# A change to a kernel

A Trainium2 kernel in raw Bass. Each change is traced through the code before it is run; then its result is given, and at the end why.

## The kernel

This version passes the check below. Parts that the changes do not touch are left out, as marked.

~~~python
from contextlib import ExitStack
import numpy as np
import concourse.bass as bass
from concourse import mybir
F32 = mybir.dt.float32
F32R = mybir.dt.float32r
I32 = mybir.dt.int32
ALU = mybir.AluOpType
ACT = mybir.ActivationFunctionType
AX_X = mybir.AxisListType.X
P = 128
TB = 512
NT = TB // P
SLOTS = 128
TOPK = 8
SEL = 64
# ... lines 17 to 20 left out
def build(nc, x, proj_w, ew, router, lam_in, g_in, b_in, out, batches, seq, experts):
    D = x.shape[1]
    KC = D // P
    FF = ew.shape[3] * 4 // (KC * 2)
    FC = FF // P
    NTOK = batches * seq
    NB = NTOK // TB
    assert seq == 2 * TB and KC == 8 and experts == (NB - 1) * EPB + 1 and experts <= SEL
    PW = ew.shape[3]
    PK = KC // 4
    assert PW == PK * 2 * FF == FC * (D // 2)
    XW = D + SEL
    HT = 2 * TB * batches
    NPJ = 4 * KC
    RN = 1.0 / D
    ctx = ExitStack()
    with ctx:
        sem_of = {}
        def sem(name):
            sem_of[name] = ctx.enter_context(nc.semaphore(name))
            return sem_of[name]
# ... lines 42 to 45 left out
        def place(name, shape, dt, at=None):
            size = int(np.prod(shape[1:])) * 4
            if at is None:
                at = top[0]
                top[0] += size
            assert at + size <= slab_bytes, (name, at, size)
            t = nc.alloc_sbuf_tensor_at(name, shape, dt, offset=slab_at + at, align_bytes=4)
            return t
        ident = place("ident", [P, P], F32)
# ... lines 55 to 58 left out
        keep = place("keep", [P, NB], F32)
        carry = place("carry", [P, KC], F32)
        start = place("start", [P, KC], F32)
        idx = place("idx", [P, SEL], I32)
        g_idx = place("g_idx", [P, 1], I32)
        s_idx = place("s_idx", [P, 1], I32)
        w_tab = place("w_tab", [P, SEL], F32)
# ... lines 66 to 68 left out
        xT_hi = place("xT_hi", [P, KC, TB], F32R)
        xT_lo = place("xT_lo", [P, KC, TB], F32R)
        at_y = top[0]
        yb = place("yb", [P, KC, TB], F32)
        z_lo = place("z_lo", [P, KC, TB], F32R, at_y)
        at_g = top[0]
        gb = place("gb", [P, KC, TB], F32)
        z_hi = place("z_hi", [P, KC, TB], F32R, at_g)
# ... lines 77 to 79 left out
        st = place("st", [P, TB], F32)
        sq = place("sq", [P, TB], F32)
        y_sum = place("y_sum", [P, TB], F32)
        q_sum = place("q_sum", [P, TB], F32)
        tok6 = place("tok6", [P, NT, P], F32)
        tok6T = place("tok6T", [P, TB], F32R)
        ln6T = place("ln6T", [P, KC, P], F32R)
        xn = place("xn", [P, D], F32)
# ... lines 88 to 92 left out
        xg = place("xg", [P, XW], F32)
# ... lines 94 to 99 left out
        ys = place("ys", [P, D], F32)
        end_e = top[0]
        top[0] = at_e
        xt = place("xt", [P, 8, D], F32)
        keys = place("keys", [P, HT // 2], F32)
# ... lines 105 to 113 stand in the diff
        rep = place("rep", [P, NT, SEL], F32)
        mk = place("mk", [P, NT, 2 * SEL], F32)
        wt = place("wt", [P, 2, NT, SEL], F32)
        m8 = place("m8", [P, NT, 8], F32)
        bn = place("bn", [P, 2, NT, 2, 6], F32)
        mv = place("mv", [P, 2, NT, 2], F32)
        ve = place("ve", [P, NT], F32)
        rs = place("rs", [P, NT], F32)
        sm = place("sm", [P, 2, NT], F32)
        nmr = place("nmr", [P, NT], F32)
# ... lines 124 to 127 left out
        l1 = place("l1", [P, SLOTS], F32)
        l2 = place("l2", [SEL, 2 * SLOTS], F32)
        lf = place("lf", [SEL, SLOTS], F32)
        ka = place("ka", [P, SEL], I32)
        kb = place("kb", [P, SEL], I32)
        kc = place("kc", [P, SEL], I32)
        assert top[0] <= end_e, (top[0], end_e)
        psX = ctx.enter_context(nc.psum_tensor("psX", [P, 2, TB], F32))
        psH = ctx.enter_context(nc.psum_tensor("psH", [P, 2, TB], F32))
        psY = ctx.enter_context(nc.psum_tensor("psY", [P, 2, TB], F32))
        psA = ctx.enter_context(nc.psum_tensor("psA", [P, 2, TB], F32))
        chunks = lambda ps: ps[:, :, :].rearrange("p a (b c) -> p (a b) c", c=P)
        scratch = nc.dram_tensor("xn_scratch", (NTOK + P, XW), F32).ap()
        s_par = sem("s_par")
        s_const = sem("s_const")
        s_vconst = sem("s_vconst")
        s_lam = sem("s_lam")
        s_rhi, s_rlo = sem("s_rhi"), sem("s_rlo")
        s_xld = [sem(f"s_xld{u}") for u in range(8)]
        s_xst = [sem(f"s_xst{u}") for u in range(8)]
        s_wst = sem("s_wst")
        s_wtf = sem("s_wtf")
        s_spare = sem("s_spare")
        s_x0 = sem("s_x0")
        s_bn = sem("s_bn")
        s_nm = sem("s_nm")
        s_rs = sem("s_rs")
        s_xn = sem("s_xn")
# ... lines 156 to 167 stand in the diff
        s_ext = sem("s_ext")
        s_l1 = sem("s_l1")
        s_l2 = sem("s_l2")
        s_mrg = sem("s_mrg")
        s_lf = sem("s_lf")
# ... lines 173 to 190 left out
        s_lnT = sem("s_lnT")
        s_l6 = sem("s_l6")
# ... lines 193 to 229 left out
        def phases(eng, block):
            block(0, None, False)
            with eng.Fori(1, NB - 1) as j:
                block(j, EPB * (j - 1), False)
            block(NB - 1, EPB * (NB - 2), True)
        def each_qvg(eng, body):
            with eng.Fori(0, KC // 2) as mm:
                body(mm)
        def each_out(eng, last, body):
            if last:
                with eng.Fori(0, KC // 2 - 2) as mm:
                    body(mm, True, True)
                body(KC // 2 - 2, False, True)
                body(KC // 2 - 1, False, False)
# ... lines 244 to 249 stand in the diff
            eng.wait_ge(semaphore, value)
            eng.sem_inc(s_passed, 1)
        block = ctx.enter_context(nc.Block())
        @block.sync
        def _(sp):
            sp.sem_inc(s_wtf, 2)
            sp.dma_start(lam[:, :], lam_in).then_inc(s_par, 16)
            sp.dma_start(ln_g[:, :], g_in).then_inc(s_par, 16)
            sp.dma_start(ln_b[:, :], b_in).then_inc(s_par, 16)
            sp.dma_start(r_raw[:, :, :], router).then_inc(s_par, 16)
            def load_x(row, u):
# ... lines 261 to 298 stand in the diff
                sp.dma_start(pw_raw[:, slot, :, :].rearrange("p k c -> p (k c)"),
                             proj_w[row, :, :]).then_inc(s_pw[slot], 16)
            def load_piece(e, c, n_prev=None):
                if n_prev is not None:
                    sp.wait_ge(s_ewlo, n_prev)
                sp.dma_start(ew_raw[:, c % 3, :], ew[e, c, :, :]).then_inc(s_ew[c % 3], 16)
            def load_xn(row):
                sp.dma_start(xn[:, :], scratch[bass.ds(row, P), 0:D]).then_inc(s_xnl, 16)
            def load_rest(e):
                for c in range(3):
                    load_piece(e, 3 + c, PIECES * e + 1 + c)
            def load_first(e):
                for c in range(3):
# ... lines 312 to 333 stand in the diff
                if with_e:
                    load_rest(e0 + 5)
                    load_first(e0 + 6)
                else:
                    sp.wait_ge(s_l1, SLOTS // 8)
                    sp.dma_start(l2[:, SLOTS:2 * SLOTS], l1[SEL:2 * SEL, :]).then_inc(s_l2, 16)
                    for u in range(8):
                        sp.wait_ge(s_xst[u], 16 * (NB // 2))
                    sp.wait_ge(s_spare, 32)
                    load_xn(TB)
                def outp(mm, loads, splits):
                    if not last:
                        sp.wait_ge(s_xT, 4 * j + mm + 1)
                        load_xn((j + 1) * TB + (mm + 1) * P)
                    if with_e:
                        load_rest(e0 + 6 + mm)
                    for w in range(2, 4):
                        if loads:
                            load_proj(w % 2, 3 * KC + 2 * mm + w + 2, n2(j, mm, w) + 1)
                    if with_e and splits:
                        load_first(e0 + 7 + mm)
                each_out(sp, last, outp)
                if not with_e:
                    sp.wait_ge(s_ix, 5)
                    for u in range(8):
                        sp.wait_ge(s_xst[u], 16 * (NB // 2))
# ... lines 360 to 363 left out
            phases(sp, run)
        @block.gpsimd
        def _(pool):
            pool.sem_inc(s_sum, 1)
# ... lines 368 to 382 stand in the diff
                pool.tensor_tensor(rs[:, :], ve[:, :], half[:, 0:NT], ALU.pow).then_inc(s_rs, 1)
            def gather(e):
                pool.tensor_copy(g_idx[:, :], idx[:, bass.ds(e, 1)]).then_inc(s_gi, 1)
                wait_alone(pool, s_gi, e + 1)
                pool.indirect_dma_start(xg[:, :], None, scratch,
                                        bass.IndirectOffsetOnAxis(ap=g_idx[:, 0:1], axis=0)
# ... lines 389 to 393 left out
            def scatter(e):
                pool.tensor_copy(s_idx[:, :], idx[:, bass.ds(e, 1)]).then_inc(s_sci, 1)
                pool.wait_ge(s_sci, e + 1)
                wait_alone(pool, s_ys, e + 1)
                pool.indirect_dma_start(out, bass.IndirectOffsetOnAxis(ap=s_idx[:, 0:1], axis=0),
                                        ys[:, :], None, compute_op=ALU.add).then_inc(s_sc, 16)
                pool.wait_ge(s_sc, 16 * (e + 1))
                pool.sem_inc(s_ysf, 1)
            def add_sums(j, mm, h):
# ... lines 403 to 405 left out
                pool.tensor_tensor(y_sum[:, :], y_sum[:, :], yb[:, 2 * mm + h, :], ALU.add)
                pool.tensor_tensor(q_sum[:, :], q_sum[:, :], sq[:, :], ALU.add).then_inc(s_sum, 1)
            def run(j, e0, last):
# ... lines 409 to 426 left out
                if with_e:
# ... lines 428 to 430 left out
                    pool.tensor_tensor(ew_lo[:, 1, :], ew_raw[:, 1, :], ew_hi[:, 1, :].bitcast(F32),
                                       ALU.subtract).then_inc(s_ewlo, 1)
                for m in range(KC - 1):
                    pool.wait_ge(s_zhi, KC * j + m + 1)
                    pool.tensor_tensor(z_lo[:, m, :], yb[:, m, :], z_hi[:, m, :].bitcast(F32),
                                       ALU.subtract).then_inc(s_zlo, 1)
# ... lines 437 to 443 stand in the diff
                        scatter(e0 + 5 + mm)
                    pool.wait_ge(s_go, 16 * j + 8 + 2 * mm + 2 + 2)
                    pool.dma_start(out[bass.ds(j * TB, TB), bass.ds(mm * 2 * P, 2 * P)]
                                   .rearrange("(t p) c -> p t c", p=P), ot[:, :, :],
                                   accum_op=ALU.add).then_inc(s_acc, 16)
                    pool.wait_ge(s_acc, 16 * (4 * j + mm + 1))
                    pool.sem_inc(s_otf, 1)
                each_out(pool, last, outp)
                if not with_e:
                    pool.wait_ge(s_ix, 5)
                    pool.wait_ge(s_wst, 16 * NB * NT)
                    for u in range(8):
                        pool.wait_ge(s_xst[u], 16 * (NB // 2))
                    gather(0)
            phases(pool, run)
            scatter(experts - 1)
        @block.scalar
        def _(act):
# ... lines 462 to 496 stand in the diff
                    act.wait_ge(s_pj, used)
                act.activation(pw_hi[:, slot, :, :], pw_raw[:, slot, :, :], ACT.Copy).then_inc(s_pwhi, 1)
            def piece_hi(e, c, used=True):
                act.wait_ge(s_ew[c % 3], 16 * (2 * e + c // 3 + 1))
                if used:
                    act.wait_ge(s_ewu, PIECES * e + c - 2)
                act.activation(ew_hi[:, c % 3, :], ew_raw[:, c % 3, :], ACT.Copy).then_inc(s_ewhi, 1)
            def silu_h(e):
                act.wait_ge(s_ewu, PIECES * e + 4)
                act.activation(sh[:, :], psH[:, 0, 0:FF], ACT.Silu).then_inc(s_si, 1)
            def hT_hi_of(e):
                act.wait_ge(s_hT, e + 1)
                act.activation(hT_hi[:, :, :].rearrange("p f c -> p (f c)"), psX[:, 0, 0:FF],
                               ACT.Copy).then_inc(s_hhi, 1)
            def y_out(e, part=None):
# ... lines 512 to 514 left out
                for h in range(2) if part is None else (part,):
                    wait_alone(act, s_ewu, PIECES * e + 5 + h)
                    o = act.activation(ys[:, h * TB:(h + 1) * TB], psY[:, h, :], ACT.Copy,
                                       scale=w_tab[:, bass.ds(e, 1)])
                if part != 0:
                    o.then_inc(s_ys, 1)
            def gT_hi_of(e):
                wait_alone(act, s_g, 16 * (e + 1))
                act.activation(w_tab[:, bass.ds(e, 1)], xg[:, bass.ds(e + D, 1)], ACT.Copy).then_inc(s_w, 1)
                act.wait_ge(s_gT, e + 1)
                act.activation(gT_hi[:, :, :], chunks(psX), ACT.Copy).then_inc(s_ghi, 1)
# ... lines 526 to 533 left out
            def gate(j, mm, h):
                act.wait_ge(s_pj, n1(j, mm, 3 * h + 2) + 1)
                act.activation(gb[:, 2 * mm + h, :], psA[:, h, :], ACT.Silu).then_inc(s_go, 1)
            def rows6(j):
                act.wait_ge(s_tT, j + 1)
                act.activation(tok6T[:, :], psA[:, 1, :], ACT.Copy).then_inc(s_t6, 1)
            def z_his(j, i):
                for m in (2 * i, 2 * i + 1):
                    act.wait_ge(s_z, 2 * KC * j + 4 * i + 3 + m % 2)
                    act.activation(z_hi[:, m, :], yb[:, m, :], ACT.Copy).then_inc(s_zhi, 1)
            def out_copy(j, mm, w):
                act.wait_ge(s_pj, n2(j, mm, w) + 1)
                if w == 0:
                    act.wait_ge(s_otf, 4 * j + mm + 1)
                for t in (2 * w, 2 * w + 1):
                    o = act.activation(ot[:, t, :], psA[:, w, (t % 2) * 2 * P:(t % 2 + 1) * 2 * P], ACT.Copy,
                                       scale=col[:, 4, t:t + 1])
# ... lines 551 to 556 stand in the diff
                    e = None if not with_e else e0 + mm
                    S = lambda a: proj_hi(None, a % 2, half1(j, mm, a), n1(j, mm, a) - 1)
                    S(2)
                    S(3)
# ... lines 561 to 599 left out
                def outp(mm, loads, splits):
# ... lines 601 to 603 left out
                    if not last:
                        act.wait_ge(s_xT, 4 * j + mm + 1)
                        act.activation(xT_hi[:, :, bass.ds(mm * P, P)], chunks(psH), ACT.Copy).then_inc(s_xhi, 1)
# ... lines 607 to 628 left out
                    hidden_part(0)
            phases(act, run)
            hT_hi_of(experts - 1)
            y_out(experts - 1)
# ... lines 633 to 640 stand in the diff
            dve.memset(half[:, :], -0.5)
            dve.memset(wt[:, :, :, :], 0.0)
            for b in range(NB):
                dve.memset(keep[:, b:b + 1], float(b % 2))
            dve.memset(mk[:, :, :], 0.0)
            dve.memset(tok6[:, :, :], 0.0)
            dve.memset(ln6[:, :, :], 0.0).then_inc(s_vconst, 1)
            dve.wait_ge(s_vconst, 1)
# ... lines 649 to 654 left out
            six = ln6[:, :, 0:6].rearrange("p k (i r) -> p i k r", r=3)
            hi = ln2_hi[:, :, :].bitcast(F32)
            for r in (0, 2):
# ... lines 658 to 695 stand in the diff
                o.then_inc(s_tk, 1)
                own(2)
                dve.tensor_tensor(shf[:, :, :], lg[:, :, :], m8[:, :, 0:1].to_broadcast([P, NT, SEL]),
                                  ALU.subtract).then_inc(s_shf, 1)
                for s in range(NT):
                    o = dve.match_replace(rep[:, s, 0:E], m8[:, s, :], lg[:, s, 0:E], NEG)
                o.then_inc(s_tk, 1)
                own(3)
                m = mk[:, :, (1 - h) * SEL:(1 - h) * SEL + E]
                dve.tensor_scalar(m, rep[:, :, 0:E], NEG, None, ALU.is_equal).then_inc(s_tk, 1)
                own(4)
                dve.wait_ge(s_ex, q + 1)
                w = wt[:, h, :, 0:E]
                dve.wait_ge(s_wtf, q + 1)
                dve.tensor_tensor(w, ex[:, :, 0:E], m, ALU.mult).then_inc(s_tk, 1)
                own(5)
                dve.tensor_reduce(sm[:, 0, :], w, AX_X, ALU.add).then_inc(s_tk, 1)
                own(6)
                dve.reciprocal(sm[:, 1, :], sm[:, 0, :]).then_inc(s_tk, 1)
                own(7)
                dve.tensor_tensor(w, w, sm[:, 1, :].unsqueeze(2).to_broadcast([P, NT, E]),
                                  ALU.mult).then_inc(s_wm, 1)
            def keys_of(pp):
                wait_alone(dve, s_mT, pp + 1)
                b = batches - 1 - pp
# ... lines 721 to 744 stand in the diff
                dve.wait_ge(s_pwhi, n + 1)
                dve.tensor_tensor(pw_lo[:, slot, :, :], pw_raw[:, slot, :, :], pw_hi[:, slot, :, :].bitcast(F32),
                                  ALU.subtract).then_inc(s_pwlo, 1)
            def piece_lo(e, c):
                dve.wait_ge(s_ewhi, PIECES * e + c + 1)
                dve.tensor_tensor(ew_lo[:, c % 3, :], ew_raw[:, c % 3, :], ew_hi[:, c % 3, :].bitcast(F32),
                                  ALU.subtract).then_inc(s_ewlo, 1)
            def hidden(e):
                dve.wait_ge(s_si, e + 1)
                dve.tensor_tensor(hh[:, :], psH[:, 1, 0:FF], sh[:, :], ALU.mult).then_inc(s_hh, 1)
# ... lines 755 to 758 left out
            def hT_lo_of(e):
                dve.wait_ge(s_hhi, e + 1)
                dve.tensor_tensor(hT_lo[:, :, :].rearrange("p f c -> p (f c)"), psX[:, 0, 0:FF],
                                  hT_hi[:, :, :].rearrange("p f c -> p (f c)").bitcast(F32),
                                  ALU.subtract).then_inc(s_hlo, 1)
            def gT_lo_of(e):
                dve.wait_ge(s_ghi, e + 1)
                dve.tensor_tensor(gT_lo[:, :, :], chunks(psX), gT_hi[:, :, :].bitcast(F32),
                                  ALU.subtract).then_inc(s_glo, 1)
            def scan(j, mm, h):
                m = 2 * mm + h
                dve.wait_ge(s_pj, n1(j, mm, 3 * h) + 1)
                dve.tensor_tensor_scan(st[:, :], lam[:, bass.ds(m, 1)].to_broadcast([P, TB]), psA[:, h, :],
                                       start[:, bass.ds(m, 1)], ALU.mult, ALU.add).then_inc(s_vq, 1)
            def times_q(j, mm, h):
# ... lines 774 to 776 left out
                dve.tensor_tensor(yb[:, m, :], psA[:, 1 - h, :], st[:, :], ALU.mult).then_inc(s_vq, 1)
                dve.tensor_copy(carry[:, bass.ds(m, 1)], st[:, TB - 1:TB]).then_inc(s_car, 1)
            def z_of(j, i):
                pair = (2 * i, 2 * i + 1)
                for m in pair:
                    dve.wait_ge(s_sh, KC * j + m + 1)
                    dve.scalar_tensor_tensor(yb[:, m, :], yb[:, m, :], ln_g[:, m:m + 1], psA[:, m % 2, :],
                                             ALU.mult, ALU.add).then_inc(s_z, 1)
                for m in pair:
                    dve.wait_ge(s_z, 2 * KC * j + 4 * i + 1 + m % 2)
                    dve.tensor_tensor(yb[:, m, :], yb[:, m, :], gb[:, m, :], ALU.mult).then_inc(s_z, 1)
            def token_var(j):
                own = lambda i: dve.wait_ge(s_col, CS * j + i)
                dve.wait_ge(s_smm, j + 1)
                dve.tensor_scalar(col[:, 0:2, :], psA[:, 0, 0:2 * NT].rearrange("p (i t) -> p i t", t=NT),
# ... lines 792 to 795 left out
                dve.tensor_tensor(col[:, 2, :], col[:, 1, :], col[:, 2, :], ALU.subtract).then_inc(s_col, 1)
                own(3)
                dve.tensor_scalar(col[:, 3, :], col[:, 2, :], 0.0, EPS, ALU.max, ALU.add).then_inc(s_col, 1)
            def token_six(j):
# ... lines 800 to 804 left out
                own(6)
                six = tok6[:, :, 0:6].rearrange("p t (i r) -> p i t r", r=3)
                hi = col_hi[:, :, :].bitcast(F32)
# ... lines 808 to 815 stand in the diff
                dve.tensor_scalar(start[:, :], carry[:, :], keep[:, bass.ds(j, 1)], None,
                                  ALU.mult).then_inc(s_st0, 1)
                wait_alone(dve, s_st0, j + 1)
                if not with_e:
                    dve.wait_ge(s_key, NB // 2)
                    dve.wait_ge(s_lam, 1)
# ... lines 822 to 851 stand in the diff
                token_var(j)
                if with_e:
                    e = e0 + 4
                    hT_lo_of(e)
                else:
                    dve.wait_ge(s_l1, SLOTS // 8)
                    dve.tensor_copy(l2[:, 0:SLOTS], l1[0:SEL, :]).then_inc(s_lf, 1)
# ... lines 859 to 873 left out
                dve.tensor_tensor(z_lo[:, KC - 1, :], yb[:, KC - 1, :], z_hi[:, KC - 1, :].bitcast(F32),
                                  ALU.subtract).then_inc(s_zlo7, 1)
                if with_e:
                    hidden_part(e + 1, c0=4)
                if not with_e:
                    dve.wait_ge(s_l2, 16)
                    dve.wait_ge(s_lf, 1)
                def outp(mm, loads, splits):
                    if with_e:
                        e = e0 + 5 + mm
# ... lines 884 to 890 stand in the diff
                        dve.tensor_tensor(xT_lo[:, :, c], chunks(psH), xT_hi[:, :, c].bitcast(F32),
                                          ALU.subtract).then_inc(s_xlo, 1)
                    if with_e:
# ... lines 894 to 903 left out
                if not with_e:
                    own = lambda i: dve.wait_ge(s_ix, i)
                    dve.wait_ge(s_lfT, 1)
                    dve.tensor_scalar(ka[:, :], psX[:, 0, 0:SEL], -1.0, float(2 * HT), ALU.mult,
                                      ALU.add).then_inc(s_ix, 1)
# ... lines 909 to 915 left out
                    dve.tensor_tensor(idx[:, 0:experts], kb[:, 0:experts], kc[:, 0:experts],
                                      ALU.add).then_inc(s_ix, 2)
# ... lines 918 to 923 left out
        @block.tensor
        def _(pe):
            def three(dst, l_hi, l_lo, r_hi_, r_lo_, first, last):
# ... lines 927 to 969 stand in the diff
                    o = three(psA[:, bank, :], pw_hi[:, slot, k, :], pw_lo[:, slot, k, :], hi[:, k, :],
                              lo[:, k, :], k == 0, k == KC - 1)
                o.then_inc(s_pj, 1)
            def qvg_proj(j, mm, a):
# ... lines 974 to 979 left out
                proj(n1(j, mm, a), a % 2, a % 2, xT_hi, xT_lo)
            def out_proj(j, mm, w, tiles=(0, 1)):
                if 0 not in tiles:
                    pass
                elif w == 0:
# ... lines 985 to 990 left out
                for t in tiles:
                    c = slice((2 * w + t) * P, (2 * w + t + 1) * P)
                    for k in range(KC):
# ... lines 994 to 997 left out
                        o = three(psA[:, w, t * 2 * P:(t + 1) * 2 * P], z_hi[:, k, c], z_lo[:, k, c],
# ... lines 999 to 1001 left out
            def gather_turn(e):
                pe.wait_ge(s_g, 16 * (e + 1))
                for k in range(KC):
                    o = pe.transpose(psX[:, k // 4, (k % 4) * P:(k % 4 + 1) * P], xg[:, k * P:(k + 1) * P],
                                     ident[:, :])
                o.then_inc(s_gT, 1)
            def hidden_mm(e, parts=range(4)):
                for c in parts:
# ... lines 1010 to 1012 left out
                    for kk in range(PK):
                        k = PK * c + kk
                        for w in range(2):
                            cols = slice((2 * kk + w) * FF, (2 * kk + w + 1) * FF)
                            o = three(psH[:, w, 0:FF], gT_hi[:, k, :], gT_lo[:, k, :], ew_hi[:, c % 3, cols],
                                      ew_lo[:, c % 3, cols], k == 0, k == KC - 1)
                    o.then_inc(s_ewu, 1)
            def hidden_turn(e):
                pe.wait_ge(s_hh, e + 1)
                for f in range(FC):
                    o = pe.transpose(psX[:, 0, f * P:(f + 1) * P], hh[:, f * P:(f + 1) * P], ident[:, :])
                o.then_inc(s_hT, 1)
            def output_mm(e, halves=range(2)):
                for h in halves:
# ... lines 1027 to 1030 left out
                    for f in range(FC):
                        cols = slice(f * TB, (f + 1) * TB)
                        o = three(psY[:, h, :], hT_hi[:, f, :], hT_lo[:, f, :], ew_hi[:, c % 3, cols],
                                  ew_lo[:, c % 3, cols], f == 0, f == FC - 1)
                    o.then_inc(s_ewu, 1)
            def token_sums(j):
# ... lines 1037 to 1039 left out
                for i, t in enumerate((y_sum, q_sum)):
                    for s in range(NT):
                        o = pe.matmul(psA[:, 0, i * NT + s:i * NT + s + 1], t[:, s * P:(s + 1) * P],
                                      ones[:, 0:1], start=True, stop=True)
                o.then_inc(s_smm, 1)
            def token_turn(j):
                pe.wait_ge(s_col, CS * j + 7)
                for t in range(NT):
                    o = pe.transpose(psA[:, 1, t * P:(t + 1) * P], tok6[:, t, :], ident[:, :])
                o.then_inc(s_tT, 1)
            def shifts(j, i):
                if i == 0:
                    pe.wait_ge(s_t6, j + 1)
                for m in (2 * i, 2 * i + 1):
                    if i > 0:
                        pe.wait_ge(s_z, 2 * KC * j + 4 * i - 3 + m % 2)
                    pe.matmul(psA[:, m % 2, :], ln6T[:, m, :], tok6T[:, :], start=True, stop=True
                              ).then_inc(s_sh, 1)
            def run(j, e0, last):
# ... lines 1059 to 1094 left out
                def outp(mm, loads, splits):
# ... lines 1096 to 1099 left out
                    if not last:
                        pe.wait_ge(s_xnl, 16 * (4 * j + mm + 1))
                        for k in range(KC):
                            o = pe.transpose(psH[:, k // 4, (k % 4) * P:(k % 4 + 1) * P],
                                             xn[:, k * P:(k + 1) * P], ident[:, :])
# ... lines 1105 to 1113 left out
                if not with_e:
                    pe.wait_ge(s_lf, 1 + SLOTS // 8)
                    pe.transpose(psX[:, 0, 0:SEL], lf[:, :], ident[0:SEL, 0:SEL]).then_inc(s_lfT, 1)
# ... lines 1117 to 1122 left out
def kernel(L0_attn_x, L0_attn_Wq, L0_attn_Wv, L0_attn_Wg, L0_attn_Wo, L0_attn_beta, L0_attn_ln_g,
# ... lines 1124 to 1126 left out
    B, S, D = L0_attn_x.shape
    E, F, _ = L0_ffn_w1.shape
    K, H = D // P, L0_attn_beta.shape[0]
    NB = B * S // TB
    cut = lambda w: np.asarray(w).reshape(K, P, K, P).transpose(2, 1, 0, 3)
    vqg = np.stack([cut(L0_attn_Wv), cut(L0_attn_Wq), cut(L0_attn_Wg)], axis=1).reshape(3 * K, P, K * P)
    steps = np.concatenate([vqg, cut(L0_attn_Wo).reshape(K, P, K * P)])
    steps = np.ascontiguousarray(np.concatenate([steps, steps[:4]]))
    up = np.stack([np.asarray(L0_ffn_w1), np.asarray(L0_ffn_v1)], axis=1)
    up = up.reshape(E, 2, F, 4, K // 4, P).transpose(0, 3, 5, 4, 1, 2).reshape(E, 4, P, -1)
    down = np.asarray(L0_ffn_w2).reshape(E, F // P, P, 2, D // 2).transpose(0, 3, 2, 1, 4).reshape(E, 2, P, -1)
# ... lines 1138 to 1153 left out
~~~

## The check

Each version is built for the chip and then run in the instruction-level simulator with its race detector on. The run must end, and the outputs must be finite and agree with the reference within bounds. A version can fail by a data race, a semaphore race, a deadlock, NaN or inf, wrong values, a read of memory that it has not written, or a refusal by the build. The simulator fills memory that was never written with NaN and refuses most reads of bytes that still belong to an earlier tile.

## Change 1, to the kernel above

~~~diff
--- before.py
+++ after.py
@@ -105,9 +105,8 @@
         key_base = place("key_base", [P, HT // 2], F32)
         key_iota = place("key_iota", [P, HT // 2], I32, top[0] - HT * 4)
         r_raw = place("r_raw", [P, KC, SEL], F32)
-        r_hi = place("r_hi", [P, KC, P], F32R)
-        r_lo = place("r_lo", [P, KC, P], F32R)
-        lgT = place("lgT", [SEL, TB], F32)
+        r_hl = place("r_hl", [P, KC, 2 * SEL], F32R)
+        lg_lo = place("lg_lo", [P, 2, NT, SEL], F32)
         lg = place("lg", [P, NT, SEL], F32)
         shf = place("shf", [P, NT, SEL], F32)
         ex = place("ex", [P, NT, SEL], F32)
@@ -156,12 +155,10 @@
         s_pT = sem("s_pT")
         s_phi, s_plo = sem("s_phi"), sem("s_plo")
         s_rt = sem("s_rt")
-        s_lgT = sem("s_lgT")
-        s_lt = sem("s_lt")
+        s_lgl = sem("s_lgl")
         s_shf = sem("s_shf")
         s_ex = sem("s_ex")
         s_tk = sem("s_tk")
-        s_mk = sem("s_mk")
         s_wm = sem("s_wm")
         s_mT = sem("s_mT")
         s_key = sem("s_key")
@@ -244,6 +241,12 @@
             else:
                 with eng.Fori(0, KC // 2) as mm:
                     body(mm, True, True)
+        def router_pairs(eng, pair):
+            pair(0, True, True)
+            if NB // 2 > 2:
+                with eng.Fori(1, NB // 2 - 1) as pp:
+                    pair(pp, False, True)
+            pair(NB // 2 - 1, False, False)
         def row_of(pp, h, s):
             return (NB - 1 - h) * TB + s * P - pp * (2 * TB)
         def wait_alone(eng, semaphore, value):
@@ -261,38 +264,33 @@
                 sp.dma_start(xt[:, u, :], x[bass.ds(row, P), :]).then_inc(s_xld[u], 16)
             for u in range(8):
                 load_x(row_of(0, u // NT, u % NT), u)
-            def copy_x(b):
-                sp.dma_start(out[bass.ds(b * TB, TB), :], x[bass.ds(b * TB, TB), :]).then_inc(s_x0, 16)
-            def router_pair(pp, more):
-                def store(h):
+            def copy_x(i):
+                sp.dma_start(out[bass.ds(i * P, P), :], x[bass.ds(i * P, P), :]).then_inc(s_x0, 16)
+            def store_w(pp, h, first=False):
+                if not first:
+                    sp.wait_ge(s_wst, 16 * NT * (2 * pp + h))
+                    sp.sem_inc(s_wtf, 1)
+                wait_alone(sp, s_wm, 2 * pp + h + 1)
+                for s in range(NT):
+                    sp.dma_start(scratch[bass.ds(row_of(pp, h, s), P), D:XW],
+                                 wt[:, h, s, :]).then_inc(s_wst, 16)
+            def router_pair(pp, first, more):
+                for h in range(2):
                     for s in range(NT):
                         u = NT * h + s
                         wait_alone(sp, s_xn, 8 * pp + u + 1)
                         sp.dma_start(scratch[bass.ds(row_of(pp, h, s), P), 0:D],
                                      xt[:, u, :]).then_inc(s_xst[u], 16)
-                def reload(h):
-                    for s in range(NT):
-                        u = NT * h + s
-                        sp.wait_ge(s_xst[u], 16 * (pp + 1))
-                        wait_alone(sp, s_pT, 8 * pp + u + 1)
-                        load_x(row_of(pp + 1, h, s), u)
-                def store_w(h):
-                    wait_alone(sp, s_wm, 2 * pp + h + 1)
-                    for s in range(NT):
-                        sp.dma_start(scratch[bass.ds(row_of(pp, h, s), P), D:XW],
-                                     wt[:, h, s, :]).then_inc(s_wst, 16)
-                    sp.wait_ge(s_wst, 16 * NT * (2 * pp + h + 1))
-                    sp.sem_inc(s_wtf, 1)
-                store(0)
-                store(1)
-                if more:
-                    reload(0)
-                copy_x(2 * pp)
-                store_w(0)
-                if more:
-                    reload(1)
-                copy_x(2 * pp + 1)
-                store_w(1)
+                    if more:
+                        for s in range(NT):
+                            u = NT * h + s
+                            sp.wait_ge(s_xst[u], 16 * (pp + 1))
+                            wait_alone(sp, s_pT, 8 * pp + u + 1)
+                            load_x(row_of(pp + 1, h, s), u)
+                    if h == 1:
+                        store_w(pp, 0, first)
+                    elif not first:
+                        store_w(pp - 1, 1)
             def load_proj(slot, row, n_prev=None):
                 if n_prev is not None:
                     sp.wait_ge(s_pwlo, n_prev)
@@ -312,22 +310,29 @@
                     load_piece(e, c, PIECES * e - 2 + c)
             load_proj(0, 0)
             load_proj(1, 1)
-            with sp.Fori(0, NB // 2 - 1) as pp:
-                router_pair(pp, True)
-            router_pair(NB // 2 - 1, False)
+            load_proj(0, 2, 1)
+            load_proj(1, 3, 2)
+            router_pairs(sp, router_pair)
+            store_w(NB // 2 - 1, 1)
             sp.dma_start(scratch[NTOK:NTOK + P, 0:D], xt[:, 0, :]).then_inc(s_spare, 16)
             sp.dma_start(scratch[NTOK:NTOK + P, D:XW], wt[:, 0, 0, :]).then_inc(s_spare, 16)
-            load_proj(0, 2, 1)
-            load_proj(1, 3, 2)
             def run(j, e0, last):
                 with_e = e0 is not None
                 def qvg(mm):
+                    per = NTOK // P // (KC // 2)
                     for a in range(2, 6):
                         load_proj(a % 2, 6 * mm + a + 2, n1(j, mm, a) + 1)
+                        if not with_e:
+                            copy_x(per * mm + a - 2)
                     if with_e:
                         load_rest(e0 + mm + 1)
                     for a in range(6, 8):
                         load_proj(a % 2, 6 * mm + a + 2, n1(j, mm, a) + 1)
+                        if not with_e:
+                            for i in range(a - 2, per - 1 if a == 6 else per):
+                                if a == 7 and i < per - 1:
+                                    continue
+                                copy_x(per * mm + i)
                     if with_e:
                         load_first(e0 + mm + 2)
                 each_qvg(sp, qvg)
@@ -368,15 +373,14 @@
             pool.sem_inc(s_otf, 1)
             pool.sem_inc(s_ysf, 1)
             pool.memset(ident[:, :], 0.0).then_inc(s_const, 1)
+            pool.wait_ge(s_const, 1)
+            pool.affine_select(out=ident[:, :], in_=ident[:, :], compare_op=ALU.not_equal, fill=1.0, base=0,
+                               pattern=[[-1, P]], channel_multiplier=1).then_inc(s_const, 1)
             for h in range(2):
-                pool.wait_ge(s_const, h + 1)
+                pool.wait_ge(s_const, h + 2)
                 pool.iota(key_iota[h * SEL:(h + 1) * SEL, :], pattern=[[-1, HT // 2]],
                           base=HT - h * (HT // 2), channel_multiplier=0).then_inc(s_const, 1)
-            pool.wait_ge(s_const, 3)
-            pool.affine_select(out=ident[:, :], in_=ident[:, :], compare_op=ALU.not_equal, fill=1.0, base=0,
-                               pattern=[[-1, P]], channel_multiplier=1).then_inc(s_const, 1)
             pool.wait_ge(s_const, 4)
-            pool.tensor_copy(key_base[:, :], key_iota[:, :]).then_inc(s_const, 1)
             pool.wait_ge(s_vconst, 1)
             with pool.Fori(0, NB) as qq:
                 pool.wait_ge(s_bn, 3 * qq + 3)
@@ -437,7 +441,7 @@
                 if with_e:
                     scatter(e0 + 4)
                 if not with_e:
-                    pool.wait_ge(s_x0, 16 * NB)
+                    pool.wait_ge(s_x0, 16 * (NTOK // P))
                 def outp(mm, loads, splits):
                     if with_e:
                         gather_next(e0 + 5 + mm)
@@ -462,35 +466,37 @@
             act.sem_inc(s_go, 2)
             act.wait_ge(s_par, 16 * N_PAR)
             act.activation(lam[:, :], lam[:, :], ACT.Sigmoid).then_inc(s_lam, 1)
-            act.wait_ge(s_vconst, 1)
-            act.activation(r_hi[:, :, 0:SEL], r_raw[:, :, :], ACT.Copy).then_inc(s_rhi, 1)
-            act.wait_ge(s_lnT, 1)
-            act.activation(ln6T[:, :, :], chunks(psX), ACT.Copy).then_inc(s_l6, 1)
-            def normalize(pp, h):
-                act.wait_ge(s_nm, 2 * pp + h + 1)
-                for s in range(NT):
-                    u = NT * h + s
-                    act.activation(xt[:, u, :], xt[:, u, :], ACT.Identity, bias=nmr[:, s:s + 1],
-                                   scale=rs[:, s:s + 1]).then_inc(s_xn, 1)
-            def router_block(pp, h, more=True):
-                q = 2 * pp + h
-                dst = (z_hi, xT_hi)[h]
-                for s in range(NT):
-                    act.wait_ge(s_pT, NT * q + s + 1)
-                    act.activation(dst[:, :, s * P:(s + 1) * P], chunks((psX, psH)[s % 2]),
-                                   ACT.Copy).then_inc(s_phi, 1)
-                if more:
-                    normalize(pp + h, 1 - h)
-                act.wait_ge(s_rt, q + 1)
-                act.activation(lgT[:, :], psA[0:SEL, 0, :], ACT.Copy).then_inc(s_lgT, 1)
-                act.wait_ge(s_shf, q + 1)
+            act.activation(r_hl[:, :, 0:SEL], r_raw[:, :, :], ACT.Copy).then_inc(s_rhi, 1)
+            def normalize(pp, h, s):
+                if s == 0:
+                    act.wait_ge(s_nm, 2 * pp + h + 1)
+                u = NT * h + s
+                act.activation(xt[:, u, :], xt[:, u, :], ACT.Identity, bias=nmr[:, s:s + 1],
+                               scale=rs[:, s:s + 1]).then_inc(s_xn, 1)
+            def exp_of(pp, h):
+                act.wait_ge(s_shf, 2 * pp + h + 1)
                 act.activation(ex[:, :, :], shf[:, :, :], ACT.Exp).then_inc(s_ex, 1)
-            normalize(0, 0)
-            with act.Fori(0, NB // 2 - 1) as pp:
-                router_block(pp, 0)
-                router_block(pp, 1)
-            router_block(NB // 2 - 1, 0)
-            router_block(NB // 2 - 1, 1, more=False)
+            def router_pair(pp, first, more):
+                for h in range(2):
+                    q = 2 * pp + h
+                    dst = (z_hi, xT_hi)[h]
+                    for s in range(NT):
+                        act.wait_ge(s_pT, NT * q + s + 1)
+                        act.activation(dst[:, :, s * P:(s + 1) * P], chunks((psX, psH)[s % 2]),
+                                       ACT.Copy).then_inc(s_phi, 1)
+                    act.wait_ge(s_rt, q + 1)
+                    act.activation(lg_lo[:, h, :, :], psA[:, h, :].rearrange("p (s e) -> p s e", e=2 * SEL)
+                                   [:, :, SEL:2 * SEL], ACT.Copy).then_inc(s_lgl, 1)
+                    nxt = h == 0 or more
+                    if nxt:
+                        normalize(pp + h, 1 - h, 0)
+                    if h == 1:
+                        exp_of(pp, 0)
+                    elif not first:
+                        exp_of(pp - 1, 1)
+                    if nxt:
+                        for s in range(1, NT):
+                            normalize(pp + h, 1 - h, s)
             def proj_hi(n, slot, hf, used):
                 act.wait_ge(s_pw[slot], 16 * (hf + 1))
                 if used is not None:
@@ -551,6 +557,12 @@
                 o.then_inc(s_go, 1)
             for n in range(2):
                 proj_hi(n, n, 0, None)
+            act.wait_ge(s_lnT, 1)
+            act.activation(ln6T[:, :, :], chunks(psX), ACT.Copy).then_inc(s_l6, 1)
+            for s in range(NT):
+                normalize(0, 0, s)
+            router_pairs(act, router_pair)
+            exp_of(NB // 2 - 1, 1)
             def run(j, e0, last):
                 with_e = e0 is not None
                 def qvg(mm):
@@ -633,8 +645,6 @@
         @block.vector
         def _(dve):
             dve.sem_inc(s_vq, 1)
-            dve.memset(r_hi[:, :, :].bitcast(F32), 0.0)
-            dve.memset(r_lo[:, :, :].bitcast(F32), 0.0)
             dve.memset(carry[:, :], 0.0).then_inc(s_car, 1)
             dve.memset(idx[:, :], 0)
             dve.memset(ones[:, :], 1.0)
@@ -658,38 +668,39 @@
                 dve.tensor_copy(six[:, :, :, r], hi)
             dve.tensor_tensor(six[:, :, :, 1], ln2[:, :, :], hi, ALU.subtract).then_inc(s_ln, 1)
             dve.wait_ge(s_rhi, 1)
-            dve.tensor_tensor(r_lo[:, :, 0:SEL], r_raw[:, :, :], r_hi[:, :, 0:SEL].bitcast(F32),
+            dve.tensor_tensor(r_hl[:, :, SEL:2 * SEL], r_raw[:, :, :], r_hl[:, :, 0:SEL].bitcast(F32),
                               ALU.subtract).then_inc(s_rlo, 1)
-            def norm_block(pp, h):
+            def stats_tile(pp, h, s):
+                dve.wait_ge(s_xld[NT * h + s], 16 * (pp + 1))
+                for i in range(2):
+                    o = dve.bn_stats(bn[:, h, s, i, :], xt[:, NT * h + s, i * TB:(i + 1) * TB])
+                if s == NT - 1:
+                    o.then_inc(s_bn, 1)
+            def stats_of(pp, h):
                 q = 2 * pp + h
-                for s in range(NT):
-                    dve.wait_ge(s_xld[NT * h + s], 16 * (pp + 1))
-                    for i in range(2):
-                        o = dve.bn_stats(bn[:, h, s, i, :], xt[:, NT * h + s, i * TB:(i + 1) * TB])
-                o.then_inc(s_bn, 1)
                 wait_alone(dve, s_bn, 3 * q + 1)
                 for s in range(NT):
                     o = dve.bn_aggr(mv[:, h, s, :], bn[:, h, s, :, :].rearrange("p a b -> p (a b)"))
                 o.then_inc(s_bn, 1)
                 dve.wait_ge(s_bn, 3 * q + 2)
                 dve.tensor_scalar(ve[:, :], mv[:, h, :, 1], EPS, None, ALU.add).then_inc(s_bn, 1)
-                dve.wait_ge(s_rs, q + 1)
+            def shift_of(pp, h):
+                dve.wait_ge(s_rs, 2 * pp + h + 1)
                 dve.scalar_tensor_tensor(nmr[:, :], mv[:, h, :, 0], -1.0, rs[:, :], ALU.mult,
                                          ALU.mult).then_inc(s_nm, 1)
-            def lows(pp, h):
+            def low(pp, h, s):
                 dst, hi = ((z_lo, z_hi), (xT_lo, xT_hi))[h]
-                for s in range(NT):
-                    dve.wait_ge(s_phi, NT * (2 * pp + h) + s + 1)
-                    c = slice(s * P, (s + 1) * P)
-                    dve.tensor_tensor(dst[:, :, c], chunks((psX, psH)[s % 2]), hi[:, :, c].bitcast(F32),
-                                      ALU.subtract).then_inc(s_plo, 1)
+                dve.wait_ge(s_phi, NT * (2 * pp + h) + s + 1)
+                c = slice(s * P, (s + 1) * P)
+                dve.tensor_tensor(dst[:, :, c], chunks((psX, psH)[s % 2]), hi[:, :, c].bitcast(F32),
+                                  ALU.subtract).then_inc(s_plo, 1)
             def top8_of(pp, h):
                 q = 2 * pp + h
                 E = experts
                 own = lambda i: dve.wait_ge(s_tk, TKS * q + i)
-                dve.wait_ge(s_lt, q + 1)
-                dve.tensor_copy(lg[:, :, :], psA[:, 1, 0:NT * SEL].rearrange("p (s e) -> p s e", e=SEL)
-                                ).then_inc(s_tk, 1)
+                dve.wait_ge(s_lgl, q + 1)
+                dve.tensor_tensor(lg[:, :, :], psA[:, h, :].rearrange("p (s e) -> p s e", e=2 * SEL)
+                                  [:, :, 0:SEL], lg_lo[:, h, :, :], ALU.add).then_inc(s_tk, 1)
                 wait_alone(dve, s_tk, TKS * q + 1)
                 for s in range(NT):
                     o = dve.max(m8[:, s, :], lg[:, s, 0:E])
@@ -721,24 +732,27 @@
                 view = lambda t: t[:, :].rearrange("p (s b) -> p s b", b=batches)[:, :, bass.ds(b, 1)]
                 dve.scalar_tensor_tensor(view(keys), psY[:, 0, :].unsqueeze(2), float(HT), view(key_base),
                                          ALU.mult, ALU.add).then_inc(s_key, 1)
-            def pair(pp, more):
-                lows(pp, 0)
-                norm_block(pp, 1)
-                top8_of(pp, 0)
-                lows(pp, 1)
-                if more:
-                    norm_block(pp + 1, 0)
-                top8_of(pp, 1)
-                keys_of(pp)
-            dve.wait_ge(s_const, 5)
-            norm_block(0, 0)
-            with dve.Fori(0, NB // 2 - 1) as pp:
-                pair(pp, True)
-            pair(NB // 2 - 1, False)
-            def extract(src, into, n, steps, copied):
+            def router_pair(pp, first, more):
+                for h in range(2):
+                    nxt = h == 0 or more
+                    for s in range(NT):
+                        low(pp, h, s)
+                        if nxt:
+                            stats_tile(pp + h, 1 - h, s)
+                    if nxt:
+                        stats_of(pp + h, 1 - h)
+                        shift_of(pp + h, 1 - h)
+                    if h == 1:
+                        if not first:
+                            keys_of(pp - 1)
+                        top8_of(pp, 0)
+                    elif not first:
+                        top8_of(pp - 1, 1)
+            def find8(src, into, n, steps, copied):
                 dve.max(top8[0:src.shape[0], :], src).then_inc(steps, 1)
                 dve.wait_ge(steps, 2 * n + 1)
                 dve.tensor_copy(into[:, bass.ds(n * 8, 8)], top8[0:src.shape[0], :]).then_inc(copied, 1)
+            def strike8(src, n, steps):
                 dve.match_replace(src, top8[0:src.shape[0], :], src, -1.0).then_inc(steps, 1)
                 wait_alone(dve, steps, 2 * n + 2)
             def proj_lo(n, slot):
@@ -808,8 +822,18 @@
                 for r in range(2):
                     dve.tensor_copy(six[:, :, :, r], hi)
                 dve.tensor_tensor(six[:, :, :, 2], col[:, 0:2, :], hi, ALU.subtract).then_inc(s_col, 1)
+            for s in range(NT):
+                stats_tile(0, 0, s)
+            stats_of(0, 0)
+            shift_of(0, 0)
             for n in range(2):
                 proj_lo(n, n)
+            dve.wait_ge(s_const, 4)
+            dve.tensor_copy(key_base[:, :], key_iota[:, :]).then_inc(s_vconst, 1)
+            dve.wait_ge(s_vconst, 2)
+            router_pairs(dve, router_pair)
+            top8_of(NB // 2 - 1, 1)
+            keys_of(NB // 2 - 1)
             def run(j, e0, last):
                 with_e = e0 is not None
                 dve.wait_ge(s_car, KC * j + 1)
@@ -822,30 +846,37 @@
                 def qvg(mm):
                     e = None if not with_e else e0 + mm
                     S = lambda a: proj_lo(n1(j, mm, a), a % 2)
-                    def round_(r):
+                    def find(r):
                         if not with_e:
-                            extract(keys[:, :], l1, 4 * mm + r, s_ext, s_l1)
-                    round_(0)
+                            find8(keys[:, :], l1, 4 * mm + r, s_ext, s_l1)
+                    def strike(r):
+                        if not with_e:
+                            strike8(keys[:, :], 4 * mm + r, s_ext)
                     scan(j, mm, 0)
                     S(2)
-                    round_(1)
+                    find(0)
                     times_q(j, mm, 0)
                     S(3)
+                    strike(0)
                     if with_e:
                         hT_lo_of(e)
                         piece_lo(e + 1, 0)
-                    round_(2)
                     S(4)
                     if with_e:
                         piece_lo(e + 1, 1)
                         piece_lo(e + 1, 2)
                         gT_lo_of(e + 1)
-                    round_(3)
+                    find(1)
+                    strike(1)
                     scan(j, mm, 1)
                     S(5)
+                    find(2)
                     times_q(j, mm, 1)
                     S(6)
+                    strike(2)
                     S(7)
+                    find(3)
+                    strike(3)
                     if with_e:
                         hidden_part(e + 1)
                 each_qvg(dve, qvg)
@@ -884,7 +915,8 @@
                         hT_lo_of(e)
                     else:
                         for r in range(4):
-                            extract(l2[:, :], lf, 4 * mm + r, s_mrg, s_lf)
+                            find8(l2[:, :], lf, 4 * mm + r, s_mrg, s_lf)
+                            strike8(l2[:, :], 4 * mm + r, s_mrg)
                     if not last:
                         dve.wait_ge(s_xhi, 4 * j + mm + 1)
                         c = bass.ds(mm * P, P)
@@ -927,43 +959,51 @@
                 pe.matmul(dst, l_hi, r_hi_, start=first, stop=False)
                 pe.matmul(dst, l_hi, r_lo_, start=False, stop=False)
                 return pe.matmul(dst, l_lo, r_hi_, start=False, stop=last)
-            pe.wait_ge(s_const, 5)
-            pe.wait_ge(s_vconst, 1)
-            pe.wait_ge(s_rlo, 1)
+            pe.wait_ge(s_const, 2)
             pe.wait_ge(s_ln, 3)
             for k in range(KC):
                 o = pe.transpose(psX[:, k // 4, (k % 4) * P:(k % 4 + 1) * P], ln6[:, k, :], ident[:, :])
             o.then_inc(s_lnT, 1)
             pe.wait_ge(s_l6, 1)
-            def router_block(pp, h):
+            pe.wait_ge(s_rlo, 1)
+            def turn_tile(pp, h, s):
                 q = 2 * pp + h
-                hi, lo = ((z_hi, z_lo), (xT_hi, xT_lo))[h]
-                for s in range(NT):
-                    pe.wait_ge(s_xn, NT * q + s + 1)
-                    if s >= 2:
-                        pe.wait_ge(s_plo, NT * q + s - 1)
-                    bank = (psX, psH)[s % 2]
-                    for k in range(KC):
-                        o = pe.transpose(bank[:, k // 4, (k % 4) * P:(k % 4 + 1) * P],
-                                         xt[:, NT * h + s, k * P:(k + 1) * P], ident[:, :])
-                    o.then_inc(s_pT, 1)
-                pe.wait_ge(s_plo, NT * q + NT)
+                pe.wait_ge(s_xn, NT * q + s + 1)
+                if s >= 2:
+                    pe.wait_ge(s_plo, NT * q + s - 1)
                 for k in range(KC):
-                    three(psA[:, 0, :], r_hi[:, k, :], r_lo[:, k, :], hi[:, k, :], lo[:, k, :], k == 0, False)
-                    o = pe.matmul(psA[:, 0, :], r_lo[:, k, :], lo[:, k, :], start=False, stop=k == KC - 1)
-                o.then_inc(s_rt, 1)
-                wait_alone(pe, s_lgT, q + 1)
-                for s in range(NT):
-                    o = pe.transpose(psA[:, 1, s * SEL:(s + 1) * SEL], lgT[:, s * P:(s + 1) * P],
-                                     ident[0:SEL, 0:SEL])
-                o.then_inc(s_lt, 1)
-            with pe.Fori(0, NB // 2) as pp:
-                router_block(pp, 0)
-                router_block(pp, 1)
+                    o = pe.transpose((psX, psH)[s % 2][:, k // 4, (k % 4) * P:(k % 4 + 1) * P],
+                                     xt[:, NT * h + s, k * P:(k + 1) * P], ident[:, :])
+                o.then_inc(s_pT, 1)
+            def logits(pp, h, s):
+                q = 2 * pp + h
+                pe.wait_ge(s_plo, NT * q + s + 1)
+                c = slice(s * P, (s + 1) * P)
+                for k in range(KC):
+                    for i, t in enumerate(((z_hi, z_lo), (xT_hi, xT_lo))[h]):
+                        o = pe.matmul(psA[:, h, s * 2 * SEL:(s + 1) * 2 * SEL], t[:, k, c], r_hl[:, k, :],
+                                      start=k == 0 and i == 0, stop=k == KC - 1 and i == 1)
+                if s == NT - 1:
+                    o.then_inc(s_rt, 1)
+            def masks_turn(pp):
                 pe.wait_ge(s_tk, TKS * (2 * pp + 1) + 4)
                 for s in range(NT):
                     o = pe.transpose(psY[:, 0, s * P:(s + 1) * P], mk[:, s, :], ident[:, :])
                 o.then_inc(s_mT, 1)
+            def router_pair(pp, first, more):
+                for h in range(2):
+                    turn_tile(pp, h, 0)
+                    turn_tile(pp, h, 1)
+                    logits(pp, h, 0)
+                    if h == 1 and not first:
+                        masks_turn(pp - 1)
+                    turn_tile(pp, h, 2)
+                    logits(pp, h, 1)
+                    turn_tile(pp, h, 3)
+                    logits(pp, h, 2)
+                    logits(pp, h, 3)
+            router_pairs(pe, router_pair)
+            masks_turn(NB // 2 - 1)
             def proj(n, bank, slot, hi, lo):
                 pe.wait_ge(s_pwlo, n + 1)
                 for k in range(KC):
~~~

### Trace

1. Hunks in order.
- Buffers: `r_hi`, `r_lo`, `lgT` go; `r_hl` [P,8,128] and `lg_lo` [P,2,4,64] come. Per partition 10240 B go and 6144 B come, so space shrinks.
- Semaphores: `s_lgT`, `s_lt`, `s_mk` go; `s_lgl` comes.
- `router_pairs` peels the first and last pair.
- Sync: stores, reloads and `store_w` are reordered; `s_wtf` is counted anew; `copy_x` moves into block 0 in 128-row pieces; two `load_proj` calls move ahead of the router.
- Pool: `s_const` is reordered and now ends at 4; the `s_x0` target is 16·NTOK/P.
- Scalar: `r_hl` high half, `lg_lo` copies, split `normalize`, delayed `exp_of`; `proj_hi(0,1)` moves early.
- Vector: stats interleave with lows, `top8_of` runs one block late, `key_base` is copied here, `find8`/`strike8` are split.
- Tensor: tokens become stationary, `psA` bank h holds the logits, `masks_turn` is delayed.

2. Constants. Pool: memset gives 1, affine_select 2, iotas wait for 2 and 3 and give 3 and 4. PE waits for 2, which is `ident` complete. Does PE lose `ones`? `s_ln` 3 comes from Vector after its memsets. `key_iota` starts at `top[0] - HT*4`; `keys` and `key_base` take HT·2 bytes each, so it aliases `keys`. Vector copies it after `s_const` 4 and waits for `s_vconst` 2 before any `keys_of`. Earlier waits for `s_vconst` ask only for 1, and the memset alone gives that.

3. `r_hl`. Scalar writes 0:64 after `s_par`; Vector writes 64:128 after `s_rhi`; PE waits for `s_rlo`. All 128 columns are written, so the removed memsets leave no hole.

4. Logits arithmetic. Per tile, `t[:, k, c]` (128×128) against `r_hl[:, k, :]` gives 128 columns at `s*128`, four tiles filling one 2 KiB bank exactly. High and low tokens accumulate together, so columns 0:64 are x·r_hi and 64:128 are x·r_lo. `lg` adds them: all four products remain. Does `start` of tile s+1 spoil tile s? The Trainium skill's PSUM page says `first_mm` clears bits over the bank, not data. Tile s has finished its group by then. The add has one PSUM input, which is legal.

5. `psA` reuse. Can PE begin q+2 in bank h while `top8_of(q)` reads it? `logits(q+2,0)` waits for `s_plo` 4(q+2)+1. Vector issues that low after the whole of block q+1, whose end contains `top8_of(q)`. The Scalar read precedes through `s_lgl`. `lg_lo[h]` is safe by the same chain. Scalar and Vector do not read one bank together, since Vector waits for `s_lgl`.

6. `psX`/`psH`. Tile 2 waits for plo 4q+1, tile 3 for 4q+2. Tiles 0 and 1 of the next block have no such wait, but PE has passed `logits(q,3)`, which waited for 4q+4. For q=0, `s_l6` covers `psX`. Scalar overwrites `z_hi`/`xT_hi` after `s_pT` of q+2; PE completes matmuls in order, so the q logits are done.

7. Norm buffers. Single `rs`, `nmr`, `ve`: does Pool overwrite `rs` for q+1 under `normalize(q)`? `s_bn` 3(q+1)+3 comes after `low(q,3)`, which waits for phi 4q+4, issued after all four normalizations of q and gated by `s_pT`, hence by `s_xn`. `nmr` follows the same line. `ve` is rewritten after `s_rs` of q was awaited in `shift_of`.

8. `wt` and `s_wtf`. Start 2. q=0 and q=1 need 1 and 2. `store_w` of q=1 waits for `s_wst` 64, then gives 3, which `top8_of` q=2 needs: the store of q=0 has landed. Generally `store_w(q)` gives q+2 after stores through q−1. With NB=8 the last `top8_of` needs 8; q=6 gives 8. The increment precedes the `s_wm` wait, so no circle forms.

9. Masks. `masks_turn(pp-1)` in (pp,1) waits for `s_tk` of `top8_of(pp-1,1)`, run at the end of Vector's (pp,0). `top8_of(pp,0)` rewrites `mk` only after `keys_of(pp-1)` waited for `s_mT`. `masks_turn(pp)` rewrites `psY` after the later top8's step 4, which follows `keys_of(pp-1)`.

10. Deadlock over a middle pair. Vector (pp,0) ends in `top8_of(pp-1,1)`, needing `exp_of(pp-1,1)` from Scalar (pp,0). That sits after `s_rt` 2pp+1 and `s_nm` of (pp,1). PE's (pp,0) has no mask wait, and Vector issued `shift_of(pp,1)` before top8. PE (pp,1) tile 1 needs a normalization after that exp, which needs only `s_shf` from the same top8. Stats of (pp+1,0) in Vector (pp,1) need reloads made by Sync in (pp,0) after `s_pT`. Stats of (pp+1,1) in (pp+1,0) need Sync (pp,1) reloads, which lie behind `store_w(pp-1,1)` and its `s_wm` 2pp, already met. First pair: the `first` tests drop all pp−1 terms on every engine. Last: q=7 top8, exp, masks, keys and store all follow the loop. The counts meet.

11. Early projection. Sync waits for `s_pwlo` 1 and 2 before router stores. Those come from Vector after `shift_of(0,0)`, which needs Pool and the first x loads, already issued. `pw_raw` slot 0 is reloaded after both its readers. Where `pw_hi` and `pw_lo` are placed is left out; `pw_raw` was already live during the router, but aliasing of the other two is not visible.

12. `copy_x`. EPB is not shown; expert indices e0..e0+8 fit 9 per block, and with experts ≤ 64 this suggests NB=8. Then `per`=8: a=2..5 gives 0..3, a=6 gives 4,5,6, a=7 gives only 7. 32 copies give 512 = 16·32, awaited before Pool's accumulation into `out`.

13. `find8`/`strike8`. Steps are 2n+1 then 2n+2; in mm the order is find 0, strike 0, and so on to 3. `top8` is not overwritten between find and strike. `s_l1` reaches 16. `keys` is awaited at `s_key` NB//2.

14. Handover to block 0. `row_of(NB/2-1,1,0)` is 0, so `xT_hi` and `xT_lo` hold block 0. PE's last `masks_turn` waits for q=7's step 4, after both `psA` reads, before `proj` writes `psA`.

15. No fault is found. The riskiest new access is the PE write of `psA[:, h]` for q+2 against the delayed `top8_of(q)` read, closed by `pe.wait_ge(s_plo, NT * q + s + 1)` with Vector's order. What remains open is the unseen place of `pw_hi`/`pw_lo`. The forecast is a pass.

Verdict before the run: it passes the check (chance of passing: 86 in 100).

### Result

The version passed the check.

## Why change 1 passed

A near version failed with a data race:

~~~text
RaceCondition: Serialization hazard (Pool instruction with Q7 core 0 writing SBUF partitions 64-79 then Pool instruction with Q7 core 4 writing SBUF partitions 64-79): the earlier instruction is Pool instruction #9 and engine Pool is only synchronized with Pool instructions through #8 when the current instruction issues; two Q7 cores both reading, or both writing, the same 16 SBUF partitions at the same time can corrupt data and hang the Pool engine (seen on trn2 hardware). Make the Pool engine wait for the earlier instruction's completion before it issues the current one.
Earlier instruction:
[cut]
~~~

From that version to this one:

~~~diff
--- before.py
+++ after.py
@@ -268,11 +268,11 @@
                 sp.dma_start(out[bass.ds(i * P, P), :], x[bass.ds(i * P, P), :]).then_inc(s_x0, 16)
             def store_w(pp, h, first=False):
+                if not first:
+                    sp.wait_ge(s_wst, 16 * NT * (2 * pp + h))
+                    sp.sem_inc(s_wtf, 1)
                 wait_alone(sp, s_wm, 2 * pp + h + 1)
                 for s in range(NT):
                     sp.dma_start(scratch[bass.ds(row_of(pp, h, s), P), D:XW],
                                  wt[:, h, s, :]).then_inc(s_wst, 16)
-                if not first:
-                    sp.wait_ge(s_wst, 16 * NT * (2 * pp + h))
-                    sp.sem_inc(s_wtf, 1)
             def router_pair(pp, first, more):
                 for h in range(2):
@@ -381,4 +381,5 @@
                 pool.iota(key_iota[h * SEL:(h + 1) * SEL, :], pattern=[[-1, HT // 2]],
                           base=HT - h * (HT // 2), channel_multiplier=0).then_inc(s_const, 1)
+            pool.wait_ge(s_const, 4)
             pool.wait_ge(s_vconst, 1)
             with pool.Fori(0, NB) as qq:
~~~

The tightest place is the start of the Pool stream. The change makes the `h = 1` `pool.iota(key_iota[h * SEL:(h + 1) * SEL, :]` the last setup instruction. Its operand starts at partition 64, so Q7 core 0 writes partitions 64-79. The next Pool compute instruction is `pool.tensor_tensor(rs[:, :], ve[:, :], ...)`, which starts at partition 0, so core 4 writes 64-79.

In this version `pool.wait_ge(s_const, 4)` holds Pool until that iota is complete. The near version lacks the line, and its message names this pattern: core 0, then core 4, both writing 64-79. That Pool instruction #9 is this iota is likely, since the message does not name it.

The other waits do not help. `s_vconst` 1 comes from Vector's memsets, and `s_bn` 3 from `stats_of(0, 0)`, which Vector now issues before its own `dve.wait_ge(s_const, 4)`. Before the change, the last iota was followed by `pool.wait_ge(s_const, 3)` and a full-height `affine_select`, and Vector waited for `s_const` 5 before `norm_block(0, 0)`.

The deciding rule is the message's. The Trainium skill's GPSIMD page agrees that consecutive Pool instructions are no barrier between cores.

On a chip. No chip run of this version is shown, and a pass in the simulator leaves that open.

The trace in hindsight. The forecast was right. The recounted figures hold: 10240 and 6144 bytes, `s_wtf` 8 for q=7, 32 copies for 512, `row_of` 0.

Step 2 followed `s_const` to 4 but never asked what keeps the partition-64 iota apart from the first `rs` write. Step 7 checked `rs` reuse only between router blocks. The named riskiest place, step 5's `psA` reuse, is closed as stated, yet the Pool wait goes unmentioned.

Step 12 inferred NB=8 with the line of `EPB` left out. Step 11 left the places of `pw_hi` and `pw_lo` open; the pass settles that doubt for the simulator only.

To carry over. When Pool setup instructions are reordered or a Vector wait moves later, check each neighbouring pair of Pool instructions whose operands start at different partitions for a wait on the earlier one's completion, directly or through another engine.
